# A change to a kernel

A Trainium2 kernel in Tile. Each change is traced through the code before it is run; then its result is given, and at the end why.

## The inputs

From the reference program:

~~~python
kernel_name = 'mk_prb_d2_jaxref_r4_18b752'
~~~

The reference program's inputs, by name, type and shape:

~~~text
L0_attn_x: float32 [8, 512, 256]
L0_attn_W_DKV: float32 [256, 64]
L0_attn_W_UK: float32 [64, 256]
L0_attn_W_UV: float32 [64, 256]
L0_attn_W_UQ: float32 [256, 256]
L0_attn_W_O: float32 [256, 256]
L0_ffn_w1_w: float32 [1024, 256]
L0_ffn_w1_s: float32 [1024]
L0_ffn_w2_w: float32 [1024, 256]
L0_ffn_w2_s: float32 [1024]
L0_ffn_h1_w: float32 [1024, 1024]
L0_ffn_h1_s: float32 [1024]
L0_ffn_h2_w: float32 [1024, 1024]
L0_ffn_h2_s: float32 [1024]
L0_ffn_w3_w: float32 [256, 1024]
L0_ffn_w3_s: float32 [256]
L1_attn_Wqkv: float32 [768, 256]
L1_attn_Wout: float32 [256, 256]
L1_attn_Wpos: float32 [16, 4]
L1_attn_coeffs: float32 [4, 101]
L1_ffn_controller: float32 [256, 16, 4]
L1_ffn_f1: float32 [256, 16, 4, 64]
L1_ffn_f2: float32 [16, 4, 64, 256]
L1_ffn_bias: float32 [16, 4, 64]
~~~

## The kernel

This version passes the check below. Parts that the changes do not touch are left out, as marked.

~~~python
from collections import deque
from contextlib import ExitStack
import numpy as np
import concourse.bass as bass
import concourse.tile as tile
from concourse import mybir
from concourse._compat import with_exitstack
from concourse.masks import make_identity
F32 = mybir.dt.float32
F32R = mybir.dt.float32r
I32 = mybir.dt.int32
BF16 = mybir.dt.bfloat16
AF = mybir.ActivationFunctionType
ALU = mybir.AluOpType
AX = mybir.AxisListType
PSUM = bass.MemoryType.PSUM
DRAM = bass.MemoryType.DRAM
P = 128
B, S, D = 8, 512, 256
NT = B * S // P
TPB = S // P
H, HD = 16, 16
LAT = 64
HID = 1024
NO = HID // P
NTAP, NFILT, RES = 101, 4, 128
ES, ESZ, NE = 64, 64, 16
SKEW = 896
BIG = 1e30
EPS = 1e-5
C_GM = 0
C_TIE = 8
C_REV = 24
C_CAUSAL = 152
C_AFTER = 664
C_ALL = 792
# ... lines 37 to 47 left out
    at = idx[None, :] - np.arange(NTAP)[:, None]
# ... lines 49 to 52 left out
def block_kernel(ctx: ExitStack, tc: tile.TileContext, a: dict, out: bass.AP):
    nc = tc.nc
    cpool = ctx.enter_context(tc.tile_pool(name="const", bufs=1))
    dram = ctx.enter_context(tc.tile_pool(name="dram", bufs=1, space=DRAM))
    turn = [0]
    def evacuate(dst, src):
        turn[0] ^= 1
        if turn[0]:
            nc.vector.tensor_copy(dst, src)
        else:
            nc.scalar.copy(dst, src)
    x = {}
    def fetch_x(pool, b, src):
        x[b] = pool.tile([P, TPB, D], F32, tag="x", name="x")
        nc.sync.dma_start(x[b], src[b * S : (b + 1) * S, :].rearrange("(t p) d -> p t d", p=P))
    def leave_x(b, dst):
        nc.sync.dma_start(dst[b * S : (b + 1) * S, :].rearrange("(t p) d -> p t d", p=P), x[b])
    x1d = dram.tile([B * S, D], F32, name="x1d")
    x2d = dram.tile([B * S, D], F32, name="x2d")
    xnd = dram.tile([B * P, 2 * S], F32, name="xnd")
    cst = cpool.tile([P, C_ALL], F32, name="cst")
    nc.scalar.dma_start(cst, a["cst"])
    ident = cpool.tile([P, P], F32, name="ident")
    make_identity(nc, ident)
    def load_k(pool, name, width, eng, k=D):
        t = pool.tile([P, k // P, width], F32, name=name)
        eng.dma_start(t, a[name].rearrange("(k p) n -> p k n", p=P))
        return t
    mv = cpool.tile([P, 2, NT, 2], F32, name="mv")
    rstd = cpool.tile([P, 2, NT], F32, name="rstd")
    def norm_stats(layer, b, pool):
        for t in range(TPB):
            st = pool.tile([P, 6], F32, tag="bn", name="bn")
            nc.vector.bn_stats(st, x[b][:, t, :])
            nc.vector.bn_aggr(mv[:, layer, b * TPB + t, :], st)
        ve = pool.tile([P, TPB], F32, tag="ve", name="ve")
        nc.vector.tensor_scalar_add(ve, mv[:, layer, b * TPB : (b + 1) * TPB, 1], EPS)
        sd = pool.tile([P, TPB], F32, tag="sd", name="sd")
        nc.scalar.activation(sd, ve, AF.Sqrt)
        r0 = pool.tile([P, TPB], F32, tag="r0", name="r0")
        nc.vector.reciprocal(r0, sd)
        r2 = pool.tile([P, TPB], F32, tag="r2", name="r2")
        nc.vector.tensor_mul(r2, r0, r0)
        nc.vector.tensor_mul(r2, r2, ve)
        nc.vector.tensor_scalar(r2, r2, -0.5, 1.5, ALU.mult, ALU.add)
        nc.vector.tensor_mul(rstd[:, layer, b * TPB : (b + 1) * TPB], r0, r2)
    def normalise(layer, b, t, dst):
        i = b * TPB + t
        nc.vector.tensor_scalar(
            dst, x[b][:, t, :], mv[:, layer, i, 0:1], rstd[:, layer, i : i + 1], ALU.subtract, ALU.mult
        )
    def transpose_tiles(srcs, dst, psum, tag):
        for i in range(0, len(srcs), 2):
            ps = psum.tile([P, 2, 2, P], F32, tag=tag, name="xT_ps")
            for j in range(2):
                for d in range(2):
                    nc.tensor.transpose(ps[:, d, j, :], srcs[i + j][:, d * P : (d + 1) * P], ident)
            evacuate(
                dst[:, :, i * P : (i + 2) * P],
                ps.rearrange("p d j q -> p d (j q)"),
            )
    ROW_M = 96
    identb = cpool.tile([P, P], BF16, name="identb")
    nc.vector.tensor_copy(identb, ident)
    after = cpool.tile([P, P], BF16, name="after")
    nc.vector.tensor_copy(after, cst[:, C_AFTER : C_AFTER + P])
    def split(pool, ps, scale, dst):
        hi = pool.tile([P, S], F32R, tag="hi", name="hi")
        nc.scalar.activation(hi, ps, AF.Copy, scale=scale)
        lo = pool.tile([P, S], F32R, tag="lo", name="lo")
        nc.vector.scalar_tensor_tensor(lo, ps, scale, hi.bitcast(F32), ALU.mult, ALU.subtract)
        rows = dst.rearrange("(h l i) t -> l h i t", l=2, i=HD)
        for part, t in enumerate((hi, lo)):
            nc.sync.dma_start(rows[part], t.bitcast(F32))
    class Attention:
        def __init__(self, st, causal, order, lag, stacks, bias_of, w_out, prep, done, cn_bufs):
            self.causal, self.order, self.lag, self.bias_of = causal, order, lag, bias_of
            self.w_out, self.prep, self.done = w_out, prep, done
            pool = lambda name, bufs, **k: st.enter_context(tc.tile_pool(name=name, bufs=bufs, **k))
            self.ps_s = pool("ps_s", 2, space=PSUM)
            self.ps_t = pool("ps_t", 3, space=PSUM)
            self.ps_c = pool("ps_c", 1, space=PSUM)
            self.ps_m = pool("ps_m", 2, space=PSUM)
            self.fixed = pool("stacks", 1)
            self.work = pool("aw", 2)
            self.pts = pool("pts", 10)
            self.prp = pool("prep", 2)
            self.cnp = pool("cn", cn_bufs)
            self.stacks = []
            for i in range(stacks):
                qs = self.fixed.tile([P, 4, S], F32R, name=f"qs{i}")
                ks = self.fixed.tile([P, 4, S], F32R, name=f"ks{i}")
                for t, v in ((qs, 0.0), (ks, -1.0)):
                    nc.gpsimd.memset(t[64:, :, :].bitcast(F32), 0.0)
                nc.gpsimd.memset(ks[ROW_M : ROW_M + 2, :, :].bitcast(F32), -1.0)
                self.stacks.append((qs, ks))
            self.vst = []
            for i in range(2 if causal else 1):
                v = self.fixed.tile([P, 4, TPB, 4, 2 * HD], F32, name=f"vst{i}")
                nc.gpsimd.memset(v, 1.0)
                self.vst.append(v)
            self.qd = {b: dram.tile([2 * D, S], F32, name=f"qd{int(causal)}{b}") for b in range(B)}
            self.kd = {b: dram.tile([2 * D, S], F32, name=f"kd{int(causal)}{b}") for b in range(B)}
            self.vd = {b: dram.tile([P, 4 * S], F32, name=f"vd{int(causal)}{b}") for b in range(B)}
            self.jobs = {}
            self.cn = {}
            self.tasks = deque()
        def keep_v(self, b, t, v_ps):
            nc.vector.tensor_copy(
                self.vst[b % len(self.vst)][:, :, t : t + 2, :, :HD].rearrange("p g j r e -> p j g r e"),
                v_ps.rearrange("p j (g r e) -> p j g r e", g=4, e=HD),
            )
        def leave_v(self, b):
            nc.sync.dma_start(self.vd[b], self.vst[b % len(self.vst)].rearrange("p g j r e -> p (g j r e)"))
        def load(self, t):
            if t >= len(self.order):
                return
            b, g = self.order[t]
            qs, ks = self.stacks[t % len(self.stacks)]
            rows = slice(g * 8 * HD, (g + 1) * 8 * HD)
            q = self.qd[b][rows, :].rearrange("(r p) t -> p r t", p=2 * HD)
            k = self.kd[b][rows, :].rearrange("(r p) t -> p r t", p=2 * HD)
            for i in range(2):
                nc.sync.dma_start(qs[32 * i : 32 * i + 32].bitcast(F32), q)
            nc.sync.dma_start(ks[0:32].bitcast(F32), k)
            nc.sync.dma_start(ks[32:48].bitcast(F32), k[16:32])
            nc.sync.dma_start(ks[48:64].bitcast(F32), k[0:16])
            v = self.work.tile([P, TPB, 4, 2 * HD], F32, tag="v", name="v", bufs=len(self.stacks))
            nc.sync.dma_start(v.rearrange("p j r e -> p (j r e)"), self.vd[b][:, g * S : (g + 1) * S])
            least = self.work.tile([P, TPB, 4], F32, tag="least", name="least", bufs=3)
            self.jobs[t] = {"qs": qs, "ks": ks, "v": v, "least": least, "p": {}}
        def first(self, s, r):
            t, c = divmod(s, 4)
            job = self.jobs[t]
            width = (c + 1) * P if self.causal else S
            n = max(width, 256)
            ps = self.ps_s.tile([P, S], F32, tag="s", name="s_ps")
            nc.tensor.matmul(
                ps[:, :n],
                lhsT=job["qs"][:ROW_M, r, c * P : (c + 1) * P],
                rhs=job["ks"][:ROW_M, r, :n],
                start=True,
                stop=True,
            )
            if self.causal:
                add = cst[:, C_CAUSAL + 384 - c * P : C_CAUSAL + S]
            else:
                add = self.bias_of(self.order[t][1], r, c)
            junk = self.work.tile([P, S], F32, tag="junk", name="junk")
            nc.vector.tensor_tensor_reduce(
                junk[:, :width], ps[:, :width], add, 1.0, 3e38, ALU.add, ALU.min, job["least"][:, c, r : r + 1]
            )
        def maxima(self, t):
            job = self.jobs[t]
            parts = self.work.tile([P, TPB, 2, 4], F32R, tag="parts", name="parts")
            nc.vector.tensor_copy(parts[:, :, 0, :], job["least"])
            nc.vector.tensor_tensor(parts[:, :, 1, :], job["least"], parts[:, :, 0, :].bitcast(F32), ALU.subtract)
            yield
            ps = self.ps_m.tile([8, S], F32, tag="m", name="m_ps")
            for c in range(TPB):
                nc.tensor.transpose(
                    ps[:, c * P : (c + 1) * P], parts[:, c].rearrange("p l r -> p (l r)").bitcast(F32), ident
                )
            rows = self.work.tile([8, S], F32R, tag="rows", name="rows")
            nc.scalar.copy(rows, ps)
            for part in range(2):
                nc.sync.dma_start(
                    job["qs"][ROW_M + part : ROW_M + part + 1].bitcast(F32), rows[4 * part : 4 * part + 4, :].bitcast(F32)
                )
            yield
        def second(self, n, r):
            t, j = divmod(n, 4)
            job = self.jobs[t]
            lo = j * P if self.causal else 0
            base = min(lo, 256)
            ps = self.ps_t.tile([P, S], F32, tag="t", name="t_ps")
            nc.tensor.matmul(
                ps[:, base:],
                lhsT=job["ks"][:, r, j * P : (j + 1) * P],
                rhs=job["qs"][:, r, base:],
                start=True,
                stop=not self.causal,
            )
            pt = self.pts.tile([P, S], F32, tag="pt", name="pt")
            src = ps
            if self.causal:
                nc.tensor.matmul(ps[:, lo : lo + P], lhsT=identb, rhs=after, start=False, stop=True)
            else:
                nc.vector.tensor_tensor(pt, ps, self.bias_of(self.order[t][1], r, j), ALU.add)
                src = pt
            nc.scalar.activation(pt[:, lo:], src[:, lo:], AF.Exp, scale=-1.0)
            job["p"][j, r] = pt
        def weigh(self, n):
            t, j = divmod(n, 4)
            job = self.jobs[t]
            lo = j * P if self.causal else 0
            if j == 0:
                job["ctx"] = self.ps_c.tile([P, S], F32, tag="c", name="ctx_ps")
            for r in range(4):
                nc.tensor.matmul(
                    job["ctx"][32 * r : 32 * r + 32, lo:],
                    lhsT=job["v"][:, j, r, :],
                    rhs=job["p"].pop((j, r))[:, lo:],
                    start=(j == 0),
                    stop=(j == 3),
                )
        def finish(self, t):
            b, g = self.order[t]
            cx = self.work.tile([P, S], F32, tag="cx", name="cx")
            nc.scalar.copy(cx, self.jobs[t]["ctx"])
            del self.jobs[t]
            yield
            tp = self.ps_m.tile([P, TPB, P], F32, tag="m", name="tp_ps")
            for c in range(TPB):
                nc.tensor.transpose(tp[:, c, :], cx[:, c * P : (c + 1) * P], ident)
            by_head = tp.rearrange("p c (r e) -> p c r e", e=2 * HD)
            inv = self.work.tile([P, TPB, 4], F32, tag="inv", name="inv")
            nc.vector.reciprocal(inv, by_head[:, :, :, HD])
            if b not in self.cn:
                self.cn[b] = self.cnp.tile([P, TPB, D], F32, tag="cn", name="cn")
            nc.vector.tensor_tensor(
                self.cn[b][:, :, g * 4 * HD : (g + 1) * 4 * HD].rearrange("p c (r e) -> p c r e", e=HD),
                by_head[:, :, :, :HD],
                inv.unsqueeze(3).to_broadcast([P, TPB, 4, HD]),
                ALU.mult,
            )
            yield
            if g < 3:
                return
            cn = self.cn.pop(b)
            cnT = self.work.tile([P, 2, S], F32, tag="cnT", name="cnT")
            for d in range(2):
                ps = self.ps_m.tile([P, S], F32, tag="m", name="ct_ps")
                for c in range(TPB):
                    nc.tensor.transpose(ps[:, c * P : (c + 1) * P], cn[:, c, d * P : (d + 1) * P], ident)
                nc.scalar.copy(cnT[:, d, :], ps)
                yield
            for c in range(0, TPB, 2):
                ps = self.ps_m.tile([P, 2, D], F32, tag="m", name="o_ps")
                for i in range(2):
                    for d in range(2):
                        nc.tensor.matmul(
                            ps[:, i, :],
                            lhsT=cnT[:, d, (c + i) * P : (c + i + 1) * P],
                            rhs=self.w_out[:, d, :],
                            start=(d == 0),
                            stop=(d == 1),
                        )
                nc.vector.tensor_add(x[b][:, c : c + 2, :], x[b][:, c : c + 2, :], ps)
                yield
            self.done(b)
        def run(self, extra):
            jobs = len(self.order)
            behind = deque()
            def advance(queue, n=1):
                for _ in range(n):
                    while queue:
                        try:
                            next(queue[0])
                            break
                        except StopIteration:
                            queue.popleft()
            for task in extra(-1):
                for _ in task:
                    pass
            self.load(0)
            for n in range(-self.lag, 4 * jobs + 3):
                s = n + self.lag
                if s < 4 * jobs and s % 4 == 0:
                    while self.tasks:
                        advance(self.tasks)
                    self.tasks.extend(extra(s // 4))
                if s < 4 * jobs and s % 4 == 1:
                    self.load(s // 4 + 1)
                for r in range(4):
                    if s < 4 * jobs:
                        self.first(s, r)
                    if 0 <= n < 4 * jobs:
                        self.second(n, r)
                    if r % 2:
                        advance(behind)
                    advance(self.tasks)
                if 0 <= n - 1 < 4 * jobs:
                    self.weigh(n - 1)
                    if n % 4 == 0:
                        behind.append(self.finish((n - 1) // 4))
                        advance(behind) if len(behind) == 1 else None
                if s < 4 * jobs and s % 4 == 3:
                    behind.appendleft(self.maxima(s // 4))
            while behind:
                advance(behind)
    def project(pool, psum, tag, lhs_of, rhs_of, nk, n_chunks):
        for m in range(n_chunks):
            ps = psum.tile([P, S], F32, tag=tag, name="proj_ps")
            for k in range(nk):
                nc.tensor.matmul(ps, lhsT=lhs_of(k, m), rhs=rhs_of(k), start=(k == 0), stop=(k == nk - 1))
            yield m, ps
    vbias = dram.tile([H, 2 * S], F32, name="vbias")
    with ExitStack() as layer0:
        wpool = layer0.enter_context(tc.tile_pool(name="ffw", bufs=1))
        scales = {}
        for name in ("s1", "s2", "sh1", "sh2"):
            scales[name] = wpool.tile([P, NO], F32, name=name)
            nc.gpsimd.dma_start(scales[name], a[name])
        s3 = wpool.tile([P, D], F32, name="s3")
        nc.gpsimd.dma_start(s3, a["s3"].partition_broadcast(P))
        ffw = (("w1T", D, HID), ("w2T", D, HID), ("h1T", HID, HID), ("h2T", HID, HID), ("w3T", HID, D))
        copied = {n: dram.tile([k, w], F32, name=f"{n}_c") for n, k, w in ffw}
        somed = dram.tile([P, 1], I32, name="somed")
        flag = wpool.tile([1, 1], I32, name="flag")
        def look_at_weights(pool):
            bits = pool.tile([P, HID], I32, name="bits")
            nc.vector.memset(bits, 0)
            for n, k, w in ffw:
                nc.scalar.dma_start(copied[n], a[n])
                rows = HID // w
                for r in range(0, k // P, rows):
                    st = pool.tile([P, rows, w], F32, tag="st", name="st", bufs=2)
                    nc.scalar.dma_start(st, a[n][r * P : (r + rows) * P, :].rearrange("(k p) n -> p k n", p=P))
                    nc.vector.tensor_tensor(
                        bits, bits, st.rearrange("p k n -> p (k n)").bitcast(I32), ALU.bitwise_or
                    )
                    yield
            some = pool.tile([P, 1], I32, name="some")
            nc.vector.tensor_single_scalar(bits, bits, 4095, ALU.bitwise_and)
            nc.vector.tensor_reduce(some, bits, AX.X, ALU.max)
            nc.sync.dma_start(somed, some)
            row = pool.tile([1, P], I32, name="row")
            nc.sync.dma_start(row, somed.rearrange("p o -> o p"))
            nc.vector.tensor_reduce(flag, row, AX.X, ALU.max)
            yield
        with ExitStack() as st:
            qkvw = st.enter_context(tc.tile_pool(name="qkvw", bufs=1))
            wdkv = load_k(qkvw, "wdkv", LAT, nc.scalar)
            wuq = load_k(qkvw, "wuq", D, nc.scalar)
            wuk = qkvw.tile([LAT, D], F32, name="wuk")
            nc.scalar.dma_start(wuk, a["wuk"])
            wuv = qkvw.tile([LAT, D], F32, name="wuv")
            nc.scalar.dma_start(wuv, a["wuv"])
            wo = load_k(qkvw, "wo", D, nc.scalar)
            xpool = st.enter_context(tc.tile_pool(name="x0", bufs=4))
            sp = st.enter_context(tc.tile_pool(name="setup", bufs=1))
            looks = look_at_weights(sp)
            coef = sp.tile([NFILT, NTAP], F32, name="coef")
            nc.gpsimd.dma_start(coef, a["coeffs"])
            wpos = sp.tile([NFILT, H], F32, name="wpos")
            nc.gpsimd.dma_start(wpos, a["wposT"])
            def bias_by_distance():
                t_ps = att.ps_m.tile([NTAP, H], F32, tag="m", name="t_ps")
                nc.tensor.matmul(t_ps, lhsT=coef, rhs=wpos, start=True, stop=True)
                taps = sp.tile([NTAP, H], F32, name="taps")
                nc.vector.tensor_scalar_mul(taps, t_ps, -1.0)
                yield
                for i in range(2):
                    half = slice(i * S, (i + 1) * S)
                    ramp = sp.tile([NTAP, S], F32, tag="ramp", name="ramp")
                    nc.gpsimd.dma_start(ramp, a["ramp"][:, half])
                    vb_ps = att.ps_m.tile([H, S], F32, tag="m", name="vb_ps")
                    nc.tensor.matmul(vb_ps, lhsT=taps, rhs=ramp, start=True, stop=True)
                    vb = sp.tile([H, S], F32, tag="vb", name="vb")
                    evacuate(vb, vb_ps)
                    nc.gpsimd.dma_start(vbias[:, half], vb)
                    yield
            def prep0(b):
                pool, psum = att.prp, att.ps_m
                fetch_x(xpool, b, a["x"])
                norm_stats(0, b, pool)
                xn = [pool.tile([P, D], F32, tag="xn", name="xn", bufs=4) for _ in range(TPB)]
                for t in range(TPB):
                    normalise(0, b, t, xn[t])
                yield
                xnT = pool.tile([P, 2, S], F32, tag="xnT", name="xnT")
                for i in range(0, TPB, 2):
                    transpose_tiles(xn[i : i + 2], xnT[:, :, i * P : (i + 2) * P], psum, "m")
                    yield
                nc.sync.dma_start(xnd[b * P : (b + 1) * P, :], xnT.rearrange("p k n -> p (k n)"))
                c_ps = psum.tile([LAT, S], F32, tag="m", name="c_ps")
                for k in range(2):
                    nc.tensor.matmul(c_ps, lhsT=wdkv[:, k, :], rhs=xnT[:, k, :], start=(k == 0), stop=(k == 1))
                ckv = pool.tile([LAT, S], F32, tag="ckv", name="ckv")
                evacuate(ckv, c_ps)
                yield
                for m, ps in project(
                    pool, psum, "m", lambda k, m: wuq[:, k, m * P : (m + 1) * P], lambda k: xnT[:, k, :], 2, 2
                ):
                    split(pool, ps, -(HD**-0.5), att.qd[b][2 * m * P : 2 * (m + 1) * P, :])
                    yield
                for m, ps in project(pool, psum, "m", lambda k, m: wuk[:, m * P : (m + 1) * P], lambda k: ckv, 1, 2):
                    split(pool, ps, 1.0, att.kd[b][2 * m * P : 2 * (m + 1) * P, :])
                    yield
                for t in range(0, TPB, 2):
                    v_ps = psum.tile([P, 2, D], F32, tag="m", name="v_ps")
                    for j in range(2):
                        nc.tensor.matmul(
                            v_ps[:, j, :], lhsT=ckv[:, (t + j) * P : (t + j + 1) * P], rhs=wuv, start=True, stop=True
                        )
                    att.keep_v(b, t, v_ps)
                    yield
                att.leave_v(b)
            def extra0(t):
                if t < 0:
                    return [prep0(0)]
                more = []
                if t % 4 == 0 and t // 4 + 1 < B:
                    more.append(prep0(t // 4 + 1))
                if t == 2:
                    more.append(bias_by_distance())
                if t % 4 in (2, 3):
                    more.append(iter([next(looks, None) for _ in range(2)]))
                return more
            att = Attention(
                st, True, [(b, g) for b in range(B) for g in range(4)], 7, 4, None, wo, None, lambda b: leave_x(b, x1d), 2
            )
            att.run(extra0)
            for _ in looks:
                pass
        def feed_forward(fast):
            WT = F32R if fast else F32
            with ExitStack() as st:
                wp = st.enter_context(tc.tile_pool(name="ffm", bufs=1))
                xin = st.enter_context(tc.tile_pool(name="ffx", bufs=2))
                hid = st.enter_context(tc.tile_pool(name="hid", bufs=2))
                tmp = st.enter_context(tc.tile_pool(name="fft", bufs=2))
                ps_f = st.enter_context(tc.tile_pool(name="ps_f", bufs=6, space=PSUM))
                ps_o = st.enter_context(tc.tile_pool(name="ps_o", bufs=2, space=PSUM))
                xT = {}
                def fetch(b):
                    xT[b] = xin.tile([P, 2, S], F32, tag="xT", name="xT")
                    nc.sync.dma_start(xT[b].rearrange("p k n -> p (k n)"), xnd[b * P : (b + 1) * P, :])
                    fetch_x(xin, b, x1d)
                fetch(0)
                ws = {}
                for n, k, w in ffw:
                    ws[n] = wp.tile([P, k // P, w], WT, name=f"{n}_m")
                    src = (copied[n] if fast else a[n]).rearrange("(k p) n -> p k n", p=P)
                    dst = ws[n].bitcast(F32) if fast else ws[n]
                    for q in range(0, k // P, 2):
                        nc.sync.dma_start(dst[:, q : q + 2, :], src[:, q : q + 2, :])
                def parts(t, k, value):
                    if not fast:
                        return
                    nc.vector.tensor_copy(t[0][:, k, :], value)
                    nc.vector.tensor_tensor(t[1][:, k, :], value, t[0][:, k, :].bitcast(F32), ALU.subtract)
                def hidden(n):
                    if fast:
                        return [hid.tile([P, n, S], F32R, tag=f"h{n}{i}", name=f"h{n}{i}") for i in range(2)]
                    return [hid.tile([P, n, S], F32, tag=f"h{n}", name=f"h{n}")]
                def product(ps, pairs):
                    for i, (l, r) in enumerate(pairs):
                        nc.tensor.matmul(ps, lhsT=l, rhs=r, start=(i == 0), stop=(i == len(pairs) - 1))
                for b in range(B):
# ... lines 504 to 512 left out
                    def place(t, o):
                        return tmp.tile([P, S], F32, tag="hf", name="hf") if fast else t[0][:, o, :]
                    for o in range(NO):
                        cols = slice(o * P, (o + 1) * P)
                        gate = ps_f.tile([P, S], F32, tag="f", name="gate")
                        product(gate, [(ws["w1T"][:, k, cols], p[:, k, :]) for k in range(2) for p in xs])
                        val = ps_f.tile([P, S], F32, tag="f", name="val")
                        product(val, [(ws["w2T"][:, k, cols], p[:, k, :]) for k in range(2) for p in xs])
                        sg = tmp.tile([P, S], F32, tag="sg", name="sg")
# ... lines 522 to 525 left out
                    for w, sc in (("h1T", "sh1"), ("h2T", "sh2")):
                        hb = hidden(NO)
                        for o in range(NO):
                            cols = slice(o * P, (o + 1) * P)
                            ps = ps_f.tile([P, S], F32, tag="f", name="hid_ps")
# ... lines 531 to 535 left out
                    for t in range(TPB):
                        rows = slice(t * P, (t + 1) * P)
                        ps = ps_o.tile([P, D], F32, tag="o", name="ffo")
                        product(ps, [(p[:, k, rows], ws["w3T"][:, k, :]) for k in range(NO) for p in ha])
                        y = tmp.tile([P, D], F32, tag="y", name="y")
# ... lines 541 to 549 left out
    x3d = dram.tile([B * S, D], F32, name="x3d")
    xn1d = dram.tile([B * S, D], F32, name="xn1d")
    with ExitStack() as st:
        lpool = st.enter_context(tc.tile_pool(name="l1", bufs=1))
        xpool = st.enter_context(tc.tile_pool(name="x1", bufs=2))
        bpool = st.enter_context(tc.tile_pool(name="bias", bufs=2))
        skp = st.enter_context(tc.tile_pool(name="skew", bufs=1))
        wqkv = load_k(lpool, "wqkvT", 3 * D, nc.scalar)
        wout = load_k(lpool, "woutT", D, nc.scalar)
        bias = {}
        def build_bias(g):
            bias[g] = []
            for r in range(4):
                h = 4 * g + r
                sk = skp.tile([P, SKEW], F32, tag="sk", name="sk")
                row = vbias[h : h + 1, 0:1]
                nc.sync.dma_start(sk, bass.AP(row.tensor, row.offset, [[1, P], [1, SKEW]]))
                t = bpool.tile([P, SKEW], F32, tag=f"bias{r}", name=f"bias{r}")
                bias[g].append(t)
                for i in range(2):
                    cols = slice(i * (SKEW // 2), (i + 1) * (SKEW // 2))
                    ps = att1.ps_m.tile([P, SKEW // 2], F32, tag="m", name="b_ps")
                    nc.tensor.matmul(ps, lhsT=cst[:, C_REV : C_REV + P], rhs=sk[:, cols], start=True, stop=True)
                    evacuate(t[:, cols], ps)
                    yield
        def prep1(b):
            pool, psum = att1.prp, att1.ps_m
            fetch_x(xpool, b, x2d)
            xn = pool.tile([P, TPB, D], F32, tag="xn", name="xn", bufs=1)
            for t in range(TPB):
                normalise(1, b, t, xn[:, t, :])
            nc.sync.dma_start(xn1d[b * S : (b + 1) * S, :].rearrange("(t p) d -> p t d", p=P), xn)
            yield
            xt = pool.tile([P, 2, S], F32, tag="xt", name="xt", bufs=1)
            for i in range(0, TPB, 2):
                transpose_tiles([xn[:, i + j, :] for j in range(2)], xt[:, :, i * P : (i + 2) * P], psum, "m")
                yield
            for kind, dst, scale in ((0, att1.qd, -(HD**-0.5)), (1, att1.kd, 1.0)):
                for m, ps in project(
                    pool,
                    psum,
                    "m",
                    lambda k, m: wqkv[:, k, kind * D + m * P : kind * D + (m + 1) * P],
                    lambda k: xt[:, k, :],
                    2,
                    2,
                ):
                    split(pool, ps, scale, dst[b][2 * m * P : 2 * (m + 1) * P, :])
                    yield
            for t in range(0, TPB, 2):
                v_ps = psum.tile([P, 2, D], F32, tag="m", name="v_ps")
                for j in range(2):
                    for k in range(2):
                        nc.tensor.matmul(
                            v_ps[:, j, :],
                            lhsT=xt[:, k, (t + j) * P : (t + j + 1) * P],
                            rhs=wqkv[:, k, 2 * D : 3 * D],
                            start=(k == 0),
                            stop=(k == 1),
                        )
                att1.keep_v(b, t, v_ps)
                yield
            att1.leave_v(b)
        def extra1(t):
            if t < 0:
                return [prep1(0), build_bias(0), prep1(1)]
            more = []
            if t + 2 < B:
                more.append(prep1(t + 2))
            if t % B == 1 and t // B < 3:
                more.append(build_bias(t // B + 1))
            if t >= 3 * B - 1 and t < 4 * B - 1:
                fetch_x(xpool, t - (3 * B - 1), x2d)
            return more
        att1 = Attention(
            st,
            False,
            [(b, g) for g in range(4) for b in range(B)],
            5,
            3,
            lambda g, r, c: bias[g][r][:, (TPB - 1 - c) * P : (TPB - 1 - c) * P + S],
            wout,
            None,
            lambda b: leave_x(b, x3d),
            B,
        )
        att1.run(extra1)
    NG = 64
    TT = 8
    NQ = 4
    QS = ES // NQ
    with ExitStack() as st:
        fpool = st.enter_context(tc.tile_pool(name="experts", bufs=1))
        xpool = st.enter_context(tc.tile_pool(name="x", bufs=B))
        work = st.enter_context(tc.tile_pool(name="mw", bufs=2))
        one = st.enter_context(tc.tile_pool(name="mw1", bufs=1))
        ps_a = st.enter_context(tc.tile_pool(name="ps_a", bufs=2, space=PSUM))
        ps_b = st.enter_context(tc.tile_pool(name="ps_b", bufs=6, space=PSUM))
        ctrl = load_k(fpool, "ctrl", ES, nc.scalar)
        fbias = fpool.tile([P, ES // 2], F32, name="fbias")
        nc.scalar.dma_start(fbias, a["fbias"])
        f1, f2 = [], []
        for qd in range(NQ):
            t1 = fpool.tile([P, 2, QS * ESZ], F32, tag=f"f1_{qd}", name=f"f1_{qd}")
            nc.sync.dma_start(
                t1, a["f1"][:, qd * QS * ESZ : (qd + 1) * QS * ESZ].rearrange("(k p) n -> p k n", p=P)
            )
            f1.append(t1)
            t2 = fpool.tile([P, QS // 2, D], F32, tag=f"f2_{qd}", name=f"f2_{qd}")
            nc.sync.dma_start(
# ... lines 660 to 662 left out
        def tok(ch, tt):
            return ch * 2 + tt // TPB, tt % TPB
        def route(ch):
            perm_ps = ps_a.tile([P, TT, ES], F32, tag="a", name="perm_ps")
            for i in range(2):
                xt = one.tile([P, 2, S], F32, tag="xt", name="xt")
                transpose_tiles([xn1[2 * ch + i][:, t, :] for t in range(TPB)], xt, ps_a, "a")
                l_ps = ps_b.tile([ES, S], F32, tag="b", name="l_ps")
# ... lines 671 to 674 left out
                lg = work.tile([ES, S // NE, NE], F32, tag="lg", name="lg")
# ... lines 676 to 681 left out
                top = work.tile([ES, S // NE], F32, tag="top", name="top")
                nc.vector.tensor_reduce(top, lg, AX.X, ALU.max)
                won = work.tile([ES, S // NE, NE], F32, tag="won", name="won")
# ... lines 685 to 692 left out
            perm = work.tile([P, TT, ES], F32, tag="perm", name="perm")
            evacuate(perm, perm_ps)
            return perm
        def gather(ch, qd, perm):
            sel = work.tile([P, 2, QS, NG], F32, tag="sel", name="sel")
            permT = work.tile([P, TT, P], F32, tag="permT", name="permT")
            for t0 in range(0, TT, 4):
                pt_ps = ps_a.tile([P, 4, P], F32, tag="a", name="pmT_ps")
                for t1 in range(t0, t0 + 4, 2):
                    g_ps = ps_b.tile([P, 2, 2, P], F32, tag="b", name="g_ps")
                    for j in range(2):
                        tt = t1 + j
                        b, t = tok(ch, tt)
                        bd = work.tile([P, 8, QS], F32, tag="bd", name="bd", bufs=4)
# ... lines 707 to 728 left out
        def up(qd, sel):
            u_ps = ps_b.tile([P, QS // 2, NG], F32, tag="b", name="u_ps")
# ... lines 731 to 740 left out
            inner = work.tile([P, QS // 2, NG], F32, tag="inner", name="inner")
# ... lines 742 to 749 left out
        def combine(ch, qd, inner, permT):
            down = work.tile([P, 2, NG, QS], F32, tag="down", name="down")
            for d in range(2):
                d_ps = [ps_b.tile([P, QS // 2, NG], F32, tag="b", name="d_ps") for _ in range(2)]
# ... lines 754 to 767 left out
            for t1 in range(0, TT, 2):
                i_ps = ps_b.tile([P, 2, D], F32, tag="b", name="i_ps")
# ... lines 770 to 776 left out
                rows = work.tile([P, 2, D], F32, tag="rows", name="rows")
                evacuate(rows, i_ps)
                y_ps = ps_b.tile([P, 2, D], F32, tag="b", name="y_ps")
# ... lines 780 to 790 left out
        for b in range(B):
            xn1[b] = fpool.tile([P, TPB, D], F32, tag=f"xn{b}", name=f"xn1_{b}")
# ... lines 793 to 796 left out
        for i, (ch, qd) in enumerate(units):
# ... lines 798 to 805 left out
def kernel(**inputs):
# ... lines 807 to 809 left out
    def columns(v):
        return v.reshape(-1, P).T
# ... lines 812 to 842 left out
    for name, v in laid.items():
        v = np.ascontiguousarray(v)
        arrays[f"in_{name}"] = v
        args[name] = nc.dram_tensor(f"in_{name}", v.shape, mybir.dt.from_np(v.dtype), kind="ExternalInput").ap()
    out = nc.dram_tensor("out_0", (B * S, D), F32, kind="ExternalOutput").ap()
# ... lines 848 to 852 left out
~~~

## The check

Each version is built for the chip and then run in the instruction-level simulator with its race detector on. The run must end, and the outputs must be finite and agree with the reference within bounds. A version can fail by a data race, a semaphore race, a deadlock, NaN or inf, wrong values, a read of memory that it has not written, or a refusal by the build. The simulator fills memory that was never written with NaN and refuses most reads of bytes that still belong to an earlier tile. Tile gives a tile its slot at its first write; tiles of one tag take their slots in the order in which the code first writes them, while other ready work may be reordered; a deadlock over slots is found when the kernel is built.

## Change 1, to the kernel above

~~~diff
--- before.py
+++ after.py
@@ -81,6 +81,9 @@
     mv = cpool.tile([P, 2, NT, 2], F32, name="mv")
     rstd = cpool.tile([P, 2, NT], F32, name="rstd")
     def norm_stats(layer, b, pool):
+        for _ in norm_steps(layer, b, pool):
+            pass
+    def norm_steps(layer, b, pool):
         for t in range(TPB):
             st = pool.tile([P, 6], F32, tag="bn", name="bn")
             nc.vector.bn_stats(st, x[b][:, t, :])
@@ -88,7 +91,9 @@
         ve = pool.tile([P, TPB], F32, tag="ve", name="ve")
         nc.vector.tensor_scalar_add(ve, mv[:, layer, b * TPB : (b + 1) * TPB, 1], EPS)
         sd = pool.tile([P, TPB], F32, tag="sd", name="sd")
+        yield
         nc.scalar.activation(sd, ve, AF.Sqrt)
+        yield
         r0 = pool.tile([P, TPB], F32, tag="r0", name="r0")
         nc.vector.reciprocal(r0, sd)
         r2 = pool.tile([P, TPB], F32, tag="r2", name="r2")
@@ -102,15 +107,20 @@
             dst, x[b][:, t, :], mv[:, layer, i, 0:1], rstd[:, layer, i : i + 1], ALU.subtract, ALU.mult
         )
     def transpose_tiles(srcs, dst, psum, tag):
+        for _ in transpose_steps(srcs, dst, psum, tag, evacuate):
+            pass
+    def transpose_steps(srcs, dst, psum, tag, evacuate):
         for i in range(0, len(srcs), 2):
             ps = psum.tile([P, 2, 2, P], F32, tag=tag, name="xT_ps")
             for j in range(2):
                 for d in range(2):
                     nc.tensor.transpose(ps[:, d, j, :], srcs[i + j][:, d * P : (d + 1) * P], ident)
+            yield
             evacuate(
                 dst[:, :, i * P : (i + 2) * P],
                 ps.rearrange("p d j q -> p d (j q)"),
             )
+            yield
     ROW_M = 96
     identb = cpool.tile([P, P], BF16, name="identb")
     nc.vector.tensor_copy(identb, ident)
@@ -124,6 +134,7 @@
         rows = dst.rearrange("(h l i) t -> l h i t", l=2, i=HD)
         for part, t in enumerate((hi, lo)):
             nc.sync.dma_start(rows[part], t.bitcast(F32))
+    ORDERED = {mybir.EngineType.PE, mybir.EngineType.DVE, mybir.EngineType.Activation}
     class Attention:
         def __init__(self, st, causal, order, lag, stacks, bias_of, w_out, prep, done, cn_bufs):
             self.causal, self.order, self.lag, self.bias_of = causal, order, lag, bias_of
@@ -213,6 +224,7 @@
                 nc.tensor.transpose(
                     ps[:, c * P : (c + 1) * P], parts[:, c].rearrange("p l r -> p (l r)").bitcast(F32), ident
                 )
+            yield True
             rows = self.work.tile([8, S], F32R, tag="rows", name="rows")
             nc.scalar.copy(rows, ps)
             for part in range(2):
@@ -265,6 +277,7 @@
             tp = self.ps_m.tile([P, TPB, P], F32, tag="m", name="tp_ps")
             for c in range(TPB):
                 nc.tensor.transpose(tp[:, c, :], cx[:, c * P : (c + 1) * P], ident)
+            yield True
             by_head = tp.rearrange("p c (r e) -> p c r e", e=2 * HD)
             inv = self.work.tile([P, TPB, 4], F32, tag="inv", name="inv")
             nc.vector.reciprocal(inv, by_head[:, :, :, HD])
@@ -285,6 +298,7 @@
                 ps = self.ps_m.tile([P, S], F32, tag="m", name="ct_ps")
                 for c in range(TPB):
                     nc.tensor.transpose(ps[:, c * P : (c + 1) * P], cn[:, c, d * P : (d + 1) * P], ident)
+                yield True
                 nc.scalar.copy(cnT[:, d, :], ps)
                 yield
             for c in range(0, TPB, 2):
@@ -298,12 +312,13 @@
                             start=(d == 0),
                             stop=(d == 1),
                         )
+                yield True
                 nc.vector.tensor_add(x[b][:, c : c + 2, :], x[b][:, c : c + 2, :], ps)
                 yield
             self.done(b)
         def run(self, extra):
             jobs = len(self.order)
-            behind = deque()
+            behind, urgent, held = deque(), deque(), [None]
             def advance(queue, n=1):
                 for _ in range(n):
                     while queue:
@@ -312,41 +327,50 @@
                             break
                         except StopIteration:
                             queue.popleft()
+            def close():
+                while held[0] or urgent or behind:
+                    queue = held[0] or urgent or behind
+                    try:
+                        held[0] = queue if next(queue[0]) else None
+                        return
+                    except StopIteration:
+                        queue.popleft()
+                        held[0] = None
             for task in extra(-1):
                 for _ in task:
                     pass
             self.load(0)
-            for n in range(-self.lag, 4 * jobs + 3):
+            for n in range(-self.lag, 4 * jobs + 1):
                 s = n + self.lag
                 if s < 4 * jobs and s % 4 == 0:
                     while self.tasks:
                         advance(self.tasks)
                     self.tasks.extend(extra(s // 4))
-                if s < 4 * jobs and s % 4 == 1:
+                if s < 4 * jobs and s % 4 == 2:
                     self.load(s // 4 + 1)
                 for r in range(4):
                     if s < 4 * jobs:
                         self.first(s, r)
                     if 0 <= n < 4 * jobs:
                         self.second(n, r)
-                    if r % 2:
-                        advance(behind)
+                    if r == 1 and 0 <= n - 1 < 4 * jobs:
+                        self.weigh(n - 1)
+                        if n % 4 == 0:
+                            behind.append(self.finish(n // 4 - 1))
+                    close()
                     advance(self.tasks)
-                if 0 <= n - 1 < 4 * jobs:
-                    self.weigh(n - 1)
-                    if n % 4 == 0:
-                        behind.append(self.finish((n - 1) // 4))
-                        advance(behind) if len(behind) == 1 else None
                 if s < 4 * jobs and s % 4 == 3:
-                    behind.appendleft(self.maxima(s // 4))
-            while behind:
-                advance(behind)
-    def project(pool, psum, tag, lhs_of, rhs_of, nk, n_chunks):
+                    urgent.append(self.maxima(s // 4))
+            while behind or urgent:
+                close()
+    def project(pool, psum, tag, lhs_of, rhs_of, nk, n_chunks, keep):
         for m in range(n_chunks):
             ps = psum.tile([P, S], F32, tag=tag, name="proj_ps")
             for k in range(nk):
                 nc.tensor.matmul(ps, lhsT=lhs_of(k, m), rhs=rhs_of(k), start=(k == 0), stop=(k == nk - 1))
-            yield m, ps
+            yield None
+            keep(m, ps)
+            yield None
     vbias = dram.tile([H, 2 * S], F32, name="vbias")
     with ExitStack() as layer0:
         wpool = layer0.enter_context(tc.tile_pool(name="ffw", bufs=1))
@@ -364,11 +388,12 @@
             bits = pool.tile([P, HID], I32, name="bits")
             nc.vector.memset(bits, 0)
             for n, k, w in ffw:
-                nc.scalar.dma_start(copied[n], a[n])
+                nc.gpsimd.dma_start(copied[n], a[n])
                 rows = HID // w
                 for r in range(0, k // P, rows):
                     st = pool.tile([P, rows, w], F32, tag="st", name="st", bufs=2)
-                    nc.scalar.dma_start(st, a[n][r * P : (r + rows) * P, :].rearrange("(k p) n -> p k n", p=P))
+                    nc.gpsimd.dma_start(st, a[n][r * P : (r + rows) * P, :].rearrange("(k p) n -> p k n", p=P))
+                    yield
                     nc.vector.tensor_tensor(
                         bits, bits, st.rearrange("p k n -> p (k n)").bitcast(I32), ALU.bitwise_or
                     )
@@ -400,6 +425,7 @@
             def bias_by_distance():
                 t_ps = att.ps_m.tile([NTAP, H], F32, tag="m", name="t_ps")
                 nc.tensor.matmul(t_ps, lhsT=coef, rhs=wpos, start=True, stop=True)
+                yield
                 taps = sp.tile([NTAP, H], F32, name="taps")
                 nc.vector.tensor_scalar_mul(taps, t_ps, -1.0)
                 yield
@@ -409,6 +435,7 @@
                     nc.gpsimd.dma_start(ramp, a["ramp"][:, half])
                     vb_ps = att.ps_m.tile([H, S], F32, tag="m", name="vb_ps")
                     nc.tensor.matmul(vb_ps, lhsT=taps, rhs=ramp, start=True, stop=True)
+                    yield
                     vb = sp.tile([H, S], F32, tag="vb", name="vb")
                     evacuate(vb, vb_ps)
                     nc.gpsimd.dma_start(vbias[:, half], vb)
@@ -416,36 +443,39 @@
             def prep0(b):
                 pool, psum = att.prp, att.ps_m
                 fetch_x(xpool, b, a["x"])
-                norm_stats(0, b, pool)
+                yield
+                yield from norm_steps(0, b, pool)
                 xn = [pool.tile([P, D], F32, tag="xn", name="xn", bufs=4) for _ in range(TPB)]
                 for t in range(TPB):
                     normalise(0, b, t, xn[t])
-                yield
+                    if t % 2:
+                        yield
                 xnT = pool.tile([P, 2, S], F32, tag="xnT", name="xnT")
                 for i in range(0, TPB, 2):
-                    transpose_tiles(xn[i : i + 2], xnT[:, :, i * P : (i + 2) * P], psum, "m")
-                    yield
+                    yield from transpose_steps(xn[i : i + 2], xnT[:, :, i * P : (i + 2) * P], psum, "m", evacuate)
                 nc.sync.dma_start(xnd[b * P : (b + 1) * P, :], xnT.rearrange("p k n -> p (k n)"))
                 c_ps = psum.tile([LAT, S], F32, tag="m", name="c_ps")
                 for k in range(2):
                     nc.tensor.matmul(c_ps, lhsT=wdkv[:, k, :], rhs=xnT[:, k, :], start=(k == 0), stop=(k == 1))
                 ckv = pool.tile([LAT, S], F32, tag="ckv", name="ckv")
+                yield
                 evacuate(ckv, c_ps)
                 yield
-                for m, ps in project(
-                    pool, psum, "m", lambda k, m: wuq[:, k, m * P : (m + 1) * P], lambda k: xnT[:, k, :], 2, 2
-                ):
-                    split(pool, ps, -(HD**-0.5), att.qd[b][2 * m * P : 2 * (m + 1) * P, :])
-                    yield
-                for m, ps in project(pool, psum, "m", lambda k, m: wuk[:, m * P : (m + 1) * P], lambda k: ckv, 1, 2):
-                    split(pool, ps, 1.0, att.kd[b][2 * m * P : 2 * (m + 1) * P, :])
-                    yield
+                yield from project(
+                    pool, psum, "m", lambda k, m: wuq[:, k, m * P : (m + 1) * P], lambda k: xnT[:, k, :], 2, 2,
+                    lambda m, ps: split(pool, ps, -(HD**-0.5), att.qd[b][2 * m * P : 2 * (m + 1) * P, :]),
+                )
+                yield from project(
+                    pool, psum, "m", lambda k, m: wuk[:, m * P : (m + 1) * P], lambda k: ckv, 1, 2,
+                    lambda m, ps: split(pool, ps, 1.0, att.kd[b][2 * m * P : 2 * (m + 1) * P, :]),
+                )
                 for t in range(0, TPB, 2):
                     v_ps = psum.tile([P, 2, D], F32, tag="m", name="v_ps")
                     for j in range(2):
                         nc.tensor.matmul(
                             v_ps[:, j, :], lhsT=ckv[:, (t + j) * P : (t + j + 1) * P], rhs=wuv, start=True, stop=True
                         )
+                    yield
                     att.keep_v(b, t, v_ps)
                     yield
                 att.leave_v(b)
@@ -458,14 +488,15 @@
                 if t == 2:
                     more.append(bias_by_distance())
                 if t % 4 in (2, 3):
-                    more.append(iter([next(looks, None) for _ in range(2)]))
+                    more.append(next(looks, None) for _ in range(8))
                 return more
             att = Attention(
-                st, True, [(b, g) for b in range(B) for g in range(4)], 7, 4, None, wo, None, lambda b: leave_x(b, x1d), 2
+                st, True, [(b, g) for b in range(B) for g in range(4)], 8, 4, None, wo, None, lambda b: leave_x(b, x1d), 2
             )
-            att.run(extra0)
-            for _ in looks:
-                pass
+            with tc.manual_schedule(engines=ORDERED):
+                att.run(extra0)
+                for _ in looks:
+                    pass
         def feed_forward(fast):
             WT = F32R if fast else F32
             with ExitStack() as st:
@@ -570,22 +601,28 @@
                     cols = slice(i * (SKEW // 2), (i + 1) * (SKEW // 2))
                     ps = att1.ps_m.tile([P, SKEW // 2], F32, tag="m", name="b_ps")
                     nc.tensor.matmul(ps, lhsT=cst[:, C_REV : C_REV + P], rhs=sk[:, cols], start=True, stop=True)
-                    evacuate(t[:, cols], ps)
+                    yield
+                    nc.scalar.copy(t[:, cols], ps)
                     yield
         def prep1(b):
             pool, psum = att1.prp, att1.ps_m
             fetch_x(xpool, b, x2d)
+            yield
+            yield
             xn = pool.tile([P, TPB, D], F32, tag="xn", name="xn", bufs=1)
             for t in range(TPB):
                 normalise(1, b, t, xn[:, t, :])
+                if t % 2:
+                    yield
             nc.sync.dma_start(xn1d[b * S : (b + 1) * S, :].rearrange("(t p) d -> p t d", p=P), xn)
             yield
             xt = pool.tile([P, 2, S], F32, tag="xt", name="xt", bufs=1)
             for i in range(0, TPB, 2):
-                transpose_tiles([xn[:, i + j, :] for j in range(2)], xt[:, :, i * P : (i + 2) * P], psum, "m")
-                yield
+                yield from transpose_steps(
+                    [xn[:, i + j, :] for j in range(2)], xt[:, :, i * P : (i + 2) * P], psum, "m", nc.scalar.copy
+                )
             for kind, dst, scale in ((0, att1.qd, -(HD**-0.5)), (1, att1.kd, 1.0)):
-                for m, ps in project(
+                yield from project(
                     pool,
                     psum,
                     "m",
@@ -593,9 +630,8 @@
                     lambda k: xt[:, k, :],
                     2,
                     2,
-                ):
-                    split(pool, ps, scale, dst[b][2 * m * P : 2 * (m + 1) * P, :])
-                    yield
+                    lambda m, ps: split(pool, ps, scale, dst[b][2 * m * P : 2 * (m + 1) * P, :]),
+                )
             for t in range(0, TPB, 2):
                 v_ps = psum.tile([P, 2, D], F32, tag="m", name="v_ps")
                 for j in range(2):
@@ -607,6 +643,7 @@
                             start=(k == 0),
                             stop=(k == 1),
                         )
+                yield
                 att1.keep_v(b, t, v_ps)
                 yield
             att1.leave_v(b)
@@ -625,7 +662,7 @@
             st,
             False,
             [(b, g) for g in range(4) for b in range(B)],
-            5,
+            6,
             3,
             lambda g, r, c: bias[g][r][:, (TPB - 1 - c) * P : (TPB - 1 - c) * P + S],
             wout,
@@ -633,7 +670,8 @@
             lambda b: leave_x(b, x3d),
             B,
         )
-        att1.run(extra1)
+        with tc.manual_schedule(engines=ORDERED):
+            att1.run(extra1)
     NG = 64
     TT = 8
     NQ = 4
~~~

### Trace

1. Hunks, in order.
 - `norm_steps`, `transpose_steps`: generators with yields; DVE/ACT stats, PSUM tag "m".
 - `ORDERED`: PE, DVE, Activation.
 - `maxima`, `finish`: `yield True` while an "m" tile is open (pool `ps_m`, 2 slots).
 - `run`: `close()` with `urgent`, `behind`, `held`; `load` moved from s%4==1 to 2; `weigh` moved into r==1; range ends at 4*jobs+1.
 - `project`: callback `keep`, a yield between matmul and reader.
 - `look_at_weights`: DMAs on gpsimd, one more yield. `bias_by_distance`, `prep0`: more yields. `extra0`: a lazy generator of 8 looks.
 - Layer 0: lag 7 to 8, inside `tc.manual_schedule(engines=ORDERED)`.
 - `build_bias`: yield between matmul and copy, copy fixed on ScalarE. `prep1`: more yields.
 - Layer 1: lag 5 to 6, also under `manual_schedule`.

2. What ordering changes. With PE, DVE and ACT kept in the order of the code, a tile's first write on one of them stalls everything behind it on that engine until a slot is free. A slot is free only after the old tile's last reader. If that reader comes later in the code, a cycle is possible. Each small pool needs that test. Sync and gpsimd are not in `ORDERED`, so their ready DMAs may pass one that has no slot.

3. `ps_m`, 2 slots. Tasks run one at a time from `queue[0]`, each with at most one open "m" tile. `close` sets `held[0] = queue` on True, so the same generator closes its tile before another opens. That makes one plus one, two in all, provided that the readers can run.

4. `ps_c`, 1 slot, layer 0 (lag 8). `finish(0)` is appended at n=4, r=1, and `weigh(4)` writes a new "c" at n=5, r=1. `maxima` is appended at the end of n=3 and takes n=4 r=0 (parts), r=1 (transposes), r=2 (rows). At r=3 it raises StopIteration, the loop goes on to `behind`, and `nc.scalar.copy(cx, ...)` is traced. This precedes n=5 r=1. A g=3 finish has 11 steps, from n=4 r=3 to n=7 r=1, so it ends before the next. With lag 6, `maxima` is appended at the end of n%4==1, so the finish copy comes at n%4==0, r=1. Both lags keep ahead of `weigh`.

5. `pts`, 10 slots: four from n-1 and two from n before `weigh` pops four, so six. The last `weigh(4*jobs-1)` runs at n=4*jobs, r=1, inside the shortened range, and appends the last finish; the final `while` drains it.

6. `load` at s%4==2. Layer 0, 4 stacks: job t+1 takes the stack of t-3, whose last `second` was at s=4t-1 and last `weigh` at s=4t. Layer 1, 3 stacks, lag 6: the last `second` of t-2 is at s=4t+1. Its last `weigh` is at s=4t+2, r=1, just after `load` is traced, so the DMA into "v" waits for PE. That DMA is on sync, which is unordered, and PE reaches that `weigh` without needing it.

7. Data before `load`: `prep0(b+1)` enters at t=4b, and `while self.tasks` drains it before t=4b+1; `load` of its first job comes at t=4b+3. `prep1(t+2)` is drained before t+1. Every DRAM read in `load` follows its write in the code. Looks: 22 blocks times 2 plus 1 gives 45 steps, and 16 task generators of 8 cover them.

8. `bpool`, bufs=2, tags `bias0`..`bias3`. Does `build_bias(2)` write a tile while bias 0 still has readers ahead? `order` is g-major with B=8, so job 7 is (b=7, g=0), and `second` reads `bias[0][r]` for n=28..31. `extra1(9)` adds `build_bias(2)`, since 9%8==1 and 9//8==1. That is s=36, hence n=30 with lag 6. (With lag 5 it was n=31, and there the r=0 task step followed `second(31,0)`, the last reader of `bias[0][0]`.) At t=9 `extra1` adds nothing else, so `build_bias(2)` heads the queue at once.

9. Run n=30.
 - r=0: `close` runs step 1 of `maxima(8)` (appended at the end of s=35, n=29; `finish(6)` took n=28 r=1..3, so `behind` has no further work). The task issues the sk DMA and the matmul into the first `b_ps`, "m" slot one, and yields.
 - r=1: `close` runs the `maxima` transposes into "m" slot two, with `yield True`. The task traces `nc.scalar.copy(t[:, cols], ps)`, the first write of bias 2's `bias0` tile. Its two slots hold bias 0 and bias 1; bias 1 serves jobs 8 to 15. So ACT waits for the release of `bias[0][0]`, whose last reader is `nc.vector.tensor_tensor(pt, ps, self.bias_of(...))` in `second(31, 0)`, an iteration later.
 - r=2: `close` traces `nc.scalar.copy(rows, ps)`, behind the stalled ACT copy. The task then issues the i=1 matmul into a new `b_ps`.

10. Can PE pass that matmul? Both "m" slots are taken: the first `b_ps` waits for the stalled ACT copy, and the maxima tile waits for the ACT rows copy behind it. PE therefore stops at n=30, r=2. `second(31,0)`'s matmul lies later on PE, and its DVE add needs that matmul. The cycle is: ACT copy -> DVE add of (31,0) -> PE matmul (31,0) -> PE `b_ps` matmul -> an "m" slot -> ACT copy.

11. Could the slot come otherwise? Tile tracks releases per tile after all accessors, and bias 0 still has `second(30,3)` and `second(31,r)` readers for its four tags; the `bias0` tile is read at (31,0). Without `manual_schedule` the ACT copy could be passed by the rows copy; now ACT keeps code order. The sk DMA plays no part.

12. Other places. `hi`/`lo` and `rows` slots are released by sync DMAs that need nothing later. `fetch_x` for `x1` waits on sync alone. `evacuate`'s engine alternation changes no data. In layer 0 no long-lived 2-slot tile like `bias` is written by tasks early; `vst[b % 2]` is a fixed tile whose `leave_v` read precedes its next write in the code.

13. Weighing. The arithmetic and DRAM order hold. Steps 9 and 10 give a slot cycle at job 9 of layer 1, certain if listed engines keep code order as the name and arguments indicate. A cycle over slots is found when the kernel is built. The forecast is a deadlock; the only doubt is how strictly `manual_schedule` holds ACT and PE.

Verdict before the run: it deadlocks (chance of passing: 10 in 100).

### Result

The version deadlocked.

~~~text
DeadlockException: Deadlock detected!
Tile sk_17001 (needed by I-17002, InstDMACopy from kernel.py::597) is waiting for a slot of tag 'sk' (without tag= or offset=, a tile's tag is its name) of pool 'skew' (bufs=1); all of that tag's slots are held by sk_16943.
Tile x_20064 (needed by I-20065, InstDMACopy from kernel.py::67) is waiting for a slot of tag 'x' (without tag= or offset=, a tile's tag is its name) of pool 'x1' (bufs=2); all of that tag's slots are held by x_19678, x_19871.
Tile v_17046 (needed by I-17047, InstDMACopy from kernel.py::192) is waiting for a slot of tag 'v' (without tag= or offset=, a tile's tag is its name) of pool 'aw' (bufs=3); all of that tag's slots are held by v_16452, v_16644, v_16836.
Tile bias0_16945 (needed by I-16966, InstTensorCopy from kernel.py::605) is waiting for a slot of tag 'bias0' (without tag= or offset=, a tile's tag is its name) of pool 'bias' (bufs=2); all of that tag's slots are held by bias0_14818, bias0_15273.
Tile b_ps_16980 (needed by I-16981, InstMatmult from kernel.py::603) is waiting for a slot of tag 'm' of pool 'ps_m' (bufs=2); all of that tag's slots are held by b_ps_16946, m_ps_16961.
If the tiles on a line above must be live at the same time, raise bufs= for their tag or give some of them another tag.
  line 886, in kernel: with tile.TileContext(nc) as tc:
~~~

## Trying a fix

Steps 8 to 10 found it. `bias0_16945` is bias 2's tile, its slots held by `bias0_14818` and `bias0_15273`; `b_ps_16946` and `m_ps_16961` block `b_ps_16980`. Lag 6 set it off. A repair must start `build_bias` after n=31; delaying it one job keeps the lag.

~~~diff
--- before.py
+++ after.py
@@ -654,5 +654,5 @@
             if t + 2 < B:
                 more.append(prep1(t + 2))
-            if t % B == 1 and t // B < 3:
+            if t % B == 2 and t // B < 3:
                 more.append(build_bias(t // B + 1))
             if t >= 3 * B - 1 and t < 4 * B - 1:
~~~

`build_bias(2)` now starts at s=40, n=34, after bias 0's last readers at n=31; `build_bias(3)` starts at n=66, after bias 1's at n=63. Each is drained within its job, well before first use at t=8, 16 and 24. The `sk`, `x` and `v` waits should dissolve with the cycle. What remains is a second slot cycle or a race under the new order that the deadlock hid; the other small pools count out. Chance of passing: 85 in 100.

The patched version passed the check.

The pass shows that the later start clears the deadlock under the kept lag 6 and `ORDERED`; the patched version was not run on a chip. It cures the fault, giving up one job of lead for each later bias. The same line mends `build_bias(3)`, which started at n=62 against a last read at n=63. "A repair must start `build_bias` after n=31" is false: by step 8, n=31 behind `second(31, 0)` would do.

## Why change 1 failed

The rule comes from the message and the code: when a tag is full, the write that reuses a slot must not hold up, on engines kept in code order, the last read that frees it.

Before the change two things protected these lines. Lag 5 put that write behind the last read of the tile it replaces, and Tile was free to move other ready ScalarE and PE work past a stalled instruction.

On a chip. The build stops while the instructions are being ordered, so no program exists and nothing reaches a chip.

The trace in hindsight. The forecast was right, by the right cause. Steps 8 to 10 decided it.

One step is false. Step 4: "A g=3 finish has 11 steps, from n=4 r=3 to n=7 r=1". In layer 0 the finish appended at n=4 is job 0, g=0; the first g=3 job is job 3, so the span is n=16 r=3 to n=19 r=1. The 11 steps and the conclusion stand.

The doubt about how strictly `manual_schedule` keeps ScalarE and PE in order was a guess; the deadlock, and the pass of the patched version, are consistent with code order on both.

To carry over. When a change raises a software-pipeline lag, moves work in the code or fixes the engine order, recount for each tile of a tag whose slots are reused whether the write that reuses its slot now comes before the old tile's last read in the code. Then follow what that stalled write holds up, such as PSUM slots that the last read needs.
